# A change to a kernel

A Trainium2 kernel in Tile. Each change is traced through the code before it is run; then its result is given, and at the end why.

## The inputs

The reference program's inputs, by name, type and shape:

~~~text
x: float32 [4, 384, 64, 64]
L0_conv_ln_w: float32 [384]
L0_conv_ln_b: float32 [384]
L0_conv_in_proj_w: float32 [1536, 384]
L0_conv_conv_w: float32 [768, 1, 4]
L0_conv_conv_b: float32 [768]
L0_conv_x_proj_w: float32 [56, 768]
L0_conv_dt_w: float32 [768, 24]
L0_conv_dt_b: float32 [768]
L0_conv_A_log: float32 [768, 16]
L0_conv_D: float32 [768]
L0_conv_out_proj_w: float32 [384, 768]
L1_conv_w_qkv: float32 [1152, 384]
L1_conv_b_qkv: float32 [1152]
L1_conv_w_proj: float32 [384, 384]
L1_conv_b_proj: float32 [384]
L1_conv_rel_bias: float32 [12, 7, 7]
~~~

## The kernel

This version passes the check below. Parts that the changes do not touch are left out, as marked.

~~~python
from contextlib import ExitStack
import concourse.bass as bass
import concourse.tile as tile
from concourse import mybir
from concourse.masks import make_identity
from concourse._compat import with_exitstack
F32 = mybir.dt.float32
AF = mybir.ActivationFunctionType
ALU = mybir.AluOpType
PSUM = bass.MemoryType.PSUM
DRAM = bass.MemoryType.DRAM
P = 128
C = 384
NJ = C // P
HW = 64
L = HW * HW
DI = 768
ND = DI // P
NS = 16
NG = 4
# ... lines 21 to 23 left out
T = 256
NCHUNK = L // T
TX = 512
NXT = L // TX
# ... lines 28 to 31 left out
WS = 7
PAD = WS // 2
WP = HW + 2 * PAD
RB, CB = 8, 16
# ... lines 36 to 64 left out
):
# ... lines 66 to 70 left out
    tabled = (AF.Exp, AF.Ln, AF.Silu)
    def in_order(ins):
        if last_act[0] is not None:
# ... lines 74 to 83 left out
    def act(o, i, func, **kw):
        ins = nc.scalar.activation(o, i, func, **kw)
        return in_order(ins) if func in tabled else ins
    def load_exp_ln():
        in_order(nc.scalar.preload_act_table_set("natural_log_exp_and_others"))
    const = ctx.enter_context(tc.tile_pool(name="const", bufs=1))
    small = ctx.enter_context(tc.tile_pool(name="small", bufs=2))
    dram = ctx.enter_context(tc.tile_pool(name="dram", bufs=2, space=DRAM))
    only0 = ctx.enter_context(ExitStack())
    w0 = only0.enter_context(tc.tile_pool(name="w0", bufs=1))
    st0 = small.tile([P, NJ, NXT, 6], F32, tag="st0", name="st0_0")
    mv0 = small.tile([P, NJ, 2], F32, tag="mv0", name="mv0_0")
    with tc.tile_pool(name="x0", bufs=4) as xpool:
        for t in range(NXT):
# ... lines 98 to 101 left out
            for j in range(NJ):
                nc.vector.bn_stats(st0[:, j, t, :], xx[:, j, :])
    for j in range(NJ):
        nc.vector.bn_aggr(mv0[:, j, :], st0[:, j, :, :])
    ident = const.tile([P, P], F32, name="ident")
    make_identity(nc, ident)
    ones_c = const.tile([P, P], F32, name="ones_c")
    nc.gpsimd.memset(ones_c, 1.0 / C)
# ... lines 110 to 123 left out
    grpT = const.tile([GROUPS, C], F32, name="grpT")
    nc.gpsimd.memset(grpT, 1.0)
    for base, sign in ((0, 1), (GSZ - 1, -1)):
        nc.gpsimd.affine_select(
# ... lines 128 to 132 left out
            pattern=[[sign, C]],
            channel_multiplier=-sign * GSZ,
        )
    def load(shape, src, name, pool=w0):
        t = pool.tile(shape, F32, name=name)
        nc.sync.dma_start(t, src)
        return t
    def column(src, n, name, pool=w0):
        return load([P, n], src.rearrange("(k p) -> p k", p=P), name, pool)
    w_in = load([P, NJ, 2 * DI], in_wT.rearrange("(k p) m -> p k m", p=P), "w_in")
    w_xp = load([P, ND, NX], xp_wT.rearrange("(k p) m -> p k m", p=P), "w_xp")
    w_dt = load([DTR, DI], dt_wT, "w_dt")
    w_out = load([P, ND, C], out_wT.rearrange("(k p) m -> p k m", p=P), "w_out")
    w_cv = load([P, ND, KC], conv_w.rearrange("(k p) m -> p k m", p=P), "w_cv")
    with nc.allow_non_contiguous_dma(reason="small vectors, one element per partition"):
        lnw = column(ln_w, NJ, "lnw")
        lnb = column(ln_b, NJ, "lnb")
        cvb = column(conv_b, ND, "cvb")
        dtb = column(dt_b, ND, "dtb")
        dsk = column(d_skip, ND, "dsk")
        qkb = column(qkv_b, 3 * NJ, "qkb", const)
        pjb = column(proj_b, NJ, "pjb", const)
    nega = load([P, ND, NS], a_log.rearrange("(k p) n -> p k n", p=P), "nega")
    load_exp_ln()
    act(nega, nega, AF.Exp)
    nc.vector.tensor_scalar(nega, nega, -1.0, None, ALU.mult)
    dcv = w0.tile([P, ND, KC, P], F32, name="dcv")
    for d in range(ND):
        for k in range(KC):
            nc.vector.tensor_scalar(dcv[:, d, k, :], ident, w_cv[:, d, k : k + 1], None, ALU.mult)
    dsd = w0.tile([P, ND, P], F32, name="dsd")
    for d in range(ND):
        nc.vector.tensor_scalar(dsd[:, d, :], ident, dsk[:, d : d + 1], None, ALU.mult)
    binp = w0.tile([P, 2 * ND], F32, name="binp")
    with tc.tile_pool(name="ps_fold", bufs=1, space=PSUM) as fps:
        pb0 = fps.tile([P, 512], F32, name="pb0")
        for m in range(2 * ND):
# ... lines 170 to 174 left out
        nc.vector.tensor_copy(binp, pb0[:, : 2 * ND])
    for j in range(NJ):
        nc.vector.tensor_scalar(w_in[:, j, :], w_in[:, j, :], lnw[:, j : j + 1], None, ALU.mult)
    state = w0.tile([P, ND, NS], F32, name="state")
    xb = w0.tile([P, ND, KC - 1 + T], F32, name="xb")
    bm = dram.tile([P, NH * NK], F32, name="bm", bufs=1)
    def masked(fill):
        nc.gpsimd.memset(fill, MASKED)
        nc.sync.dma_start(
            bm.rearrange("p (h k) -> p h k", h=NH),
            fill[:, :NK].unsqueeze(1).broadcast_to([P, NH, NK]),
        )
    def biased(qi):
        with nc.allow_non_contiguous_dma(reason="rows of seven, once"):
            for h in range(NH):
# ... lines 190 to 194 left out
                src = rel_bias[h].unsqueeze(0).broadcast_to([CB, WS, WS])
                nc.sync.dma_start(dst, src)
    def group_stats(mv, gm, pool, name):
        t = {}
        def over_groups(src, tag):
            t[tag] = pool.tile([P, 512], F32, tag="mm", name=f"{tag}_{name}")
            for j in range(NJ):
                nc.tensor.matmul(
                    t[tag][:GROUPS, 0:1], grp[:, j, :], src[:, j, :],
                    start=(j == 0), stop=(j == NJ - 1),
                )
        def to_channels(g, tag):
            t[tag] = pool.tile([P, 512], F32, tag="mm", name=f"{tag}_{name}")
# ... lines 208 to 214 left out
        def deviation():
            nc.vector.tensor_copy(gm[:, :, 0], t["psmc"][:, 0:NJ])
            nc.vector.tensor_tensor(dev, mv[:, :, 0:1], gm[:, :, 0:1], ALU.subtract)
            nc.vector.tensor_tensor(dev, dev, dev, ALU.mult)
            nc.vector.tensor_tensor(dev, dev, mv[:, :, 1:2], ALU.add)
        def root():
            act(grs, t["psv"][:GROUPS, 0:1], AF.Ln, bias=eps[:GROUPS])
            act(grs, grs, AF.Exp, scale=-0.5)
        return [
            lambda: over_groups(mv[:, :, 0:1], "psm"),
            lambda: nc.vector.tensor_copy(gmean, t["psm"][:GROUPS, 0:1]),
            lambda: to_channels(gmean, "psmc"),
            deviation,
            lambda: over_groups(dev, "psv"),
            root,
            lambda: to_channels(grs, "psvc"),
            lambda: nc.vector.tensor_copy(gm[:, :, 1], t["psvc"][:, 0:NJ]),
        ]
    def layer0(x1s, mvs, gms1):
# ... lines 234 to 246 stand in the diff
                parts = group_stats(mv, gms[b], ps, f"a{b}")
                def bias():
                    nc.vector.scalar_tensor_tensor(
                        gbs[b], gms[b][:, :, 0:1], -1.0, gms[b][:, :, 1:2],
                        ALU.mult, ALU.mult,
                    )
                return parts + [bias]
            for part in group_norm(0, mv0):
                part()
            def next_batch(b, at):
                st = small.tile([P, NJ, NXT, 6], F32, tag="st0", name=f"st0_{b + 1}")
                mv = small.tile([P, NJ, 2], F32, tag="mv0", name=f"mv0_{b + 1}")
                h = {}
                def load(t, j):
                    h["x"] = w1.tile([P, TX], F32, tag="xs", name=f"xs_{b}_{t}_{j}")
                    nc.sync.dma_start(
                        h["x"], x[b + 1, j * P : (j + 1) * P, t * TX : (t + 1) * TX]
                    )
                def aggregate():
                    for j in range(NJ):
# ... lines 267 to 274 stand in the diff
                    at(end + 2 + 3 * n, part)
            def bank(tag="mm", pool=ps):
                return pool.tile([P, 2, T], F32, tag=tag, name=f"{tag}_ps")
            def normed(I, h, at):
                b, i = divmod(I, NCHUNK)
                def load():
                    h["x"] = w2.tile([P, NJ, T], F32, tag="xi", name=f"xi_{b}_{i}", bufs=3)
                    nc.sync.dma_start(
                        h["x"],
                        x[b, :, i * T : (i + 1) * T].rearrange("(k p) t -> p k t", p=P),
                    )
                def by_group():
                    h["xn"] = w2.tile([P, NJ, T], F32, tag="xn", name=f"xn_{b}_{i}", bufs=1)
                    for j in range(NJ):
                        act(
                            h["xn"][:, j, :], h["x"][:, j, :], AF.Identity,
                            scale=gms[b][:, j, 1:2], bias=gbs[b][:, j, :],
                        )
                def mean(of, key):
                    h[key] = bank()
                    for j in range(NJ):
                        nc.tensor.matmul(
                            h[key][:, 0, :], ones_c, h[of][:, j, :],
                            start=(j == 0), stop=(j == NJ - 1),
                        )
                def with_row(key, op):
                    nc.vector.tensor_tensor(
                        h["xn"], h["xn"], h[key][:, 0:1, :].broadcast_to([P, NJ, T]), op
                    )
                def square():
                    h["sq"] = w1.tile([P, NJ, T], F32, tag="sq", name=f"sq_{b}_{i}")
                    act(h["sq"], h["xn"], AF.Square)
# ... lines 307 to 320 stand in the diff
                        pb[:, k, :], w_in[:, j, m * P : (m + 1) * P], xn[:, j, :],
                        start=(j == 0), stop=(j == NJ - 1),
                    )
            def conv(pb, k, d):
                for c in range(KC):
                    nc.tensor.matmul(
                        pb[:, k, :], dcv[:, d, c, :], xb[:, d, c : c + T],
                        start=(c == 0), stop=(c == KC - 1),
                    )
            def with_bias(dst, pb, bias):
                for k in range(2):
                    act(dst[:, k, :], pb[:, k, :], AF.Identity, bias=bias[:, k : k + 1])
            def prepared(I, h, at):
                b, i = divmod(I, NCHUNK)
                def kept():
                    pad = xb[:, :, 0 : KC - 1]
                    if i:
                        nc.gpsimd.tensor_copy(pad, xb[:, :, T : T + KC - 1])
# ... lines 339 to 380 stand in the diff
                        )
                def rows():
                    xd = h["xd"] = w1.tile([NX, T], F32, tag="xd", name=f"xd_{b}_{i}")
# ... lines 384 to 400 stand in the diff
                    def project():
                        t["pb"] = bank()
                        for k in range(2):
                            nc.tensor.matmul(
                                t["pb"][:, k, :],
                                w_dt[:, (2 * q + k) * P : (2 * q + k + 1) * P],
                                h["xd"][:DTR, :], start=True, stop=True,
                            )
                    def parts():
                        t["e"] = w2.tile([P, 2, T], F32, tag="sp_e", name=f"spe_{b}_{i}_{q}")
                        t["r"] = w2.tile([P, 2, T], F32, tag="sp_r", name=f"spr_{b}_{i}_{q}")
                        for k in range(2):
                            bias = dtb[:, 2 * q + k : 2 * q + k + 1]
                            act(t["e"][:, k, :], t["pb"][:, k, :], AF.Abs, bias=bias)
                            act(t["r"][:, k, :], t["pb"][:, k, :], AF.Relu, bias=bias)
                    def exped():
                        act(t["e"], t["e"], AF.Exp, scale=-1.0)
                        act(t["pb"], t["e"], AF.Identity, bias=1.0)
# ... lines 419 to 520 stand in the diff
                    )
                    if first:
                        nc.sync.dma_start(
                            x1s[b][:, i * T : (i + 1) * T].rearrange("(k p) t -> p k t", p=P),
                            h["xo"],
                        )
                def stats():
                    if i == 0:
                        st1s[b] = small.tile([P, NJ, NCHUNK, 6], F32, tag="st1", name=f"st1_{b}")
                    for m in range(NJ):
                        nc.vector.bn_stats(st1s[b][:, m, i, :], h["xo"][:, m, :])
# ... lines 532 to 565 stand in the diff
                masked(w1.tile([P, TX], F32, tag="xs", name="fill"))
            slot_of(0)(1, mask)
            for qi in range(RB):
                slot_of(3 + qi)(40, lambda qi=qi: biased(qi))
            for b in range(NB - 1):
                for n, part in enumerate(group_stats(mvs[b], gms1[b], ps, f"b{b}")):
                    slot_of((b + 1) * NCHUNK)(SLOTS + 31 + 3 * n, part)
            def run(I, a=0, z=SLOTS):
                for slot in plan[I][a:z]:
                    for what in slot:
# ... lines 576 to 608 stand in the diff
        with ExitStack() as es:
            es.enter_context(tc.manual_schedule(engines=in_step))
            ps_l = es.enter_context(tc.tile_pool(name="ps_l", bufs=4, space=PSUM))
            ps_t = es.enter_context(tc.tile_pool(name="ps_t", bufs=2, space=PSUM))
            ps_v = es.enter_context(tc.tile_pool(name="ps_v", bufs=1, space=PSUM))
            ps = es.enter_context(tc.tile_pool(name="ps1_", bufs=1, space=PSUM))
            wt = es.enter_context(tc.tile_pool(name="wt", bufs=1))
            w2 = es.enter_context(tc.tile_pool(name="v2_", bufs=2))
            bias = wt.tile([P, NH, NK], F32, name="bias")
            w_qkv = wt.tile([P, NJ, 3 * C], F32, name="w_qkv")
            nc.sync.dma_start(w_qkv, qkv_wT.rearrange("(k p) m -> p k m", p=P))
            w_pj = wt.tile([P, NJ, C], F32, name="w_pj")
            nc.sync.dma_start(w_pj, proj_wT.rearrange("(k p) m -> p k m", p=P))
            pvb = ps_t.tile([P, 512], F32, tag="pt", name="pvb")
            for m in range(NJ):
                for j in range(NJ):
                    nc.tensor.matmul(
# ... lines 626 to 629 left out
            nc.vector.tensor_tensor(pjb, pjb, pvb[:, :NJ], ALU.add)
            vds = [dram.tile([WP, WP, C], F32, tag="vd", name=f"vd_{b}") for b in range(NB)]
            def bank(pool, tag):
                return pool.tile([P, 512], F32, tag=tag, name=f"{tag}_ps")
            def projected(b, s, h, pool=ps, tag="mm"):
# ... lines 635 to 637 left out
                xr = w2.tile([P, NJ, RB + PAD, HW], F32, tag="xr", name=f"xr_{b}_{s}")
                xn = w2.tile([P, NJ, RB + PAD, HW], F32, tag="xn", name=f"xn1_{b}_{s}", bufs=1)
# ... lines 640 to 643 left out
                q = w2.tile([P, NJ, NBLK, RB, CB], F32, tag="q", name=f"q_{b}_{s}")
                k = w2.tile([P, NJ, RW, WP], F32, tag="k", name=f"k_{b}_{s}")
                h["q"], h["k"] = q, k
                yield
                for j in range(NJ):
                    nc.vector.tensor_scalar(
                        xn[:, j, :n, :], xr[:, j, :n, :], gm[:, j, 0:1], gm[:, j, 1:2],
                        ALU.subtract, ALU.mult,
                    )
                old = 0 if s == 0 else PAD
                if s:
                    nc.sync.dma_start(k[:, :, : RW - RB, :], h["before"][:, :, RB:, :])
                for m in range(NJ):
                    for r0, r1 in ((0, PAD), (PAD, n)) if s == 0 else ((PAD, n),):
                        cols = (r1 - r0) * HW
                        pk = bank(pool, tag)
                        for j in range(NJ):
                            nc.tensor.matmul(
                                pk[:, :cols], w_qkv[:, j, C + m * P : C + (m + 1) * P],
                                xn[:, j, r0:r1, :].rearrange("p r c -> p (r c)"),
                                start=(j == 0), stop=(j == NJ - 1),
                            )
                        act(
                            k[:, m, PAD + r0 : PAD + r1, PAD : PAD + HW],
# ... lines 668 to 673 left out
                nc.gpsimd.tensor_copy(
                    new[:, :, :, 0:PAD], new[:, :, :, PAD : PAD + 1].broadcast_to(edge)
                )
                nc.gpsimd.tensor_copy(
                    new[:, :, :, PAD + HW :],
                    new[:, :, :, PAD + HW - 1 : PAD + HW].broadcast_to(edge),
                )
                if s == 0:
                    nc.gpsimd.tensor_copy(
                        k[:, :, :PAD, :], k[:, :, PAD : PAD + 1, :].broadcast_to([P, NJ, PAD, WP])
                    )
                if s == NXT - 1:
                    nc.gpsimd.tensor_copy(
                        k[:, :, PAD + n :, :],
                        k[:, :, PAD + n - 1 : PAD + n, :].broadcast_to([P, NJ, RW - PAD - n, WP]),
                    )
                for r0 in range(old, n, 2):
                    rows = min(2, n - r0)
                    pv = bank(pool, tag)
                    for j in range(NJ):
                        nc.tensor.matmul(
                            pv[: rows * HW, :C],
                            xn[:, j, r0 : r0 + rows, :].rearrange("p r c -> p (r c)"),
                            w_qkv[:, j, 2 * C :],
                            start=(j == 0), stop=(j == NJ - 1),
                        )
                    v = w2.tile([P, C], F32, tag="v", name=f"v_{b}_{s}_{r0}", bufs=3)
                    nc.vector.tensor_copy(v[: rows * HW, :], pv[: rows * HW, :C])
                    for r in range(rows):
                        img = lo + r0 + r
                        src = v[r * HW : (r + 1) * HW, :]
                        to = [img + PAD]
                        if img == 0:
                            to = list(range(PAD + 1))
                        if img == HW - 1:
                            to = list(range(PAD + img, WP))
                        for y in to:
                            nc.sync.dma_start(vd[y, PAD : PAD + HW, :], src)
                            nc.sync.dma_start(
                                vd[y, 0:PAD, :].unsqueeze(0),
                                src[0:1, :].unsqueeze(1).broadcast_to([1, PAD, C]),
                            )
                            nc.sync.dma_start(
                                vd[y, PAD + HW :, :].unsqueeze(0),
                                src[HW - 1 : HW, :].unsqueeze(1).broadcast_to([1, PAD, C]),
                            )
                    yield
                for m in range(NJ):
                    pq = bank(pool, tag)
                    for j in range(NJ):
                        nc.tensor.matmul(
                            pq, w_qkv[:, j, m * P : (m + 1) * P],
                            xn[:, j, :RB, :].rearrange("p r c -> p (r c)"),
                            start=(j == 0), stop=(j == NJ - 1),
                        )
                    nc.vector.tensor_scalar(
                        q[:, m, :, :, :].rearrange("p b r c -> p r b c"),
                        pq.rearrange("p (r b c) -> p r b c", r=RB, b=NBLK),
                        qkb[:, m : m + 1], scale, ALU.add, ALU.mult,
                    )
                    yield
            def window(b, s, bl):
                vw = w2.tile([P, 3, C], F32, tag="vw", name=f"vw_{b}_{s}_{bl}", bufs=3)
# ... lines 737 to 745 left out
            def scores(b, s, bl, m, blk):
                sg = w2.tile([P, 4, NK], F32, tag="sg", name=f"sg_{b}_{s}_{bl}_{m}", bufs=4)
                mx = w2.tile([P, 4], F32, tag="mx", name=f"mx_{b}_{s}_{bl}_{m}")
                sums = w2.tile([P, 4], F32, tag="sum", name=f"sum_{b}_{s}_{bl}_{m}", bufs=4)
                for hh in range(4):
                    pr = slice(hh * HD, (hh + 1) * HD)
                    lg = bank(ps_l, "lg")
# ... lines 753 to 758 left out
                    nc.vector.tensor_tensor_reduce(
                        sg[:, hh, :], lg[:, :NK], bias[:, 4 * m + hh, :], -1.0, BIG,
                        ALU.add, ALU.min, mx[:, hh : hh + 1],
                    )
                    act(
                        sg[:, hh, :], sg[:, hh, :], AF.Exp, scale=-1.0,
# ... lines 765 to 768 left out
            def normalised(sg, sums):
                rs = w2.tile([P, 4], F32, tag="rsum", name="rsum")
                nc.vector.reciprocal(rs, sums)
                for hh in range(4):
                    nc.gpsimd.tensor_scalar(
                        sg[:, hh, :], sg[:, hh, :], rs[:, hh : hh + 1], None, ALU.mult
                    )
            def turned_pair(sg, pair):
                pt = bank(ps_t, "pt")
                for hh in range(2):
                    for c in range(2):
                        col = (2 * hh + c) * P
                        nc.tensor.transpose(
                            pt[: KN[c], col : col + P],
                            sg[:, 2 * pair + hh, KOFF[c] : KOFF[c] + KN[c]], ident,
                        )
                t = w2.tile([P, 4, P], F32, tag="ta", name="ta", bufs=4)
# ... lines 786 to 789 left out
            def turned_rest(sg):
                pt = bank(ps_t, "pt")
                for hh in range(4):
                    nc.tensor.transpose(
                        pt[: KN[2], hh * P : (hh + 1) * P], sg[:, hh, KOFF[2] :], ident
# ... lines 795 to 813 left out
            def stripe_end(b, s, aT):
# ... lines 815 to 821 left out
                def part(m):
# ... lines 823 to 848 left out
            ahead = projected(*todo[0], stripes[0], ps_l, "lg")
# ... lines 850 to 856 left out
            def begun(n):
# ... lines 858 to 860 left out
                parts = projected(*todo[n], stripes[n])
                next(parts)
                return parts
            scored, divided, turned = None, None, None
            ahead = begun(1)
            def step():
# ... lines 867 to 869 left out
                turned = None
# ... lines 871 to 882 left out
            for n, (b, s) in enumerate(todo):
                more = n + 1 < len(todo) and todo[n + 1][1] == 0
                aT = w2.tile([P, NJ, RB, HW], F32, tag="aT", name=f"aT_{b}_{s}")
                for u in range(UNITS):
# ... lines 887 to 901 left out
                    elif u == UNITS - 1:
                        for _ in ahead:
                            pass
                        ahead = begun(n + 2)
# ... lines 906 to 909 left out
                    turned = rest()
                    divided = now
            for _ in range(3):
# ... lines 913 to 915 left out
                turned = rest()
# ... lines 917 to 932 left out
    xs = g["x"]
# ... lines 934 to 967 left out
~~~

## The check

Each version is built for the chip and then run in the instruction-level simulator with its race detector on. The run must end, and the outputs must be finite and agree with the reference within bounds. A version can fail by a data race, a semaphore race, a deadlock, NaN or inf, wrong values, a read of memory that it has not written, or a refusal by the build. The simulator fills memory that was never written with NaN and refuses most reads of bytes that still belong to an earlier tile. Tile gives a tile its slot at its first write; tiles of one tag take their slots in the order in which the code first writes them, while other ready work may be reordered; a deadlock over slots is found when the kernel is built.

## Change 1, to the kernel above

~~~diff
--- before.py
+++ after.py
@@ -234,13 +234,14 @@
         with ExitStack() as es:
             es.enter_context(tc.manual_schedule(engines=in_step))
             ps_a = es.enter_context(tc.tile_pool(name="ps_a", bufs=2, space=PSUM))
-            ps_h = es.enter_context(tc.tile_pool(name="ps_h", bufs=1, space=PSUM))
-            ps_y = es.enter_context(tc.tile_pool(name="ps_y", bufs=2, space=PSUM))
-            ps = es.enter_context(tc.tile_pool(name="ps0", bufs=3, space=PSUM))
+            ps_x = es.enter_context(tc.tile_pool(name="ps_x", bufs=1, space=PSUM))
+            ps_y = es.enter_context(tc.tile_pool(name="ps_y", bufs=1, space=PSUM))
+            ps = es.enter_context(tc.tile_pool(name="ps0", bufs=4, space=PSUM))
             bc = es.enter_context(tc.tile_pool(name="bc", bufs=4))
             w1 = es.enter_context(tc.tile_pool(name="w1", bufs=1))
             w2 = es.enter_context(tc.tile_pool(name="w2", bufs=2))
             gms, gbs, st1s = {}, {}, {}
+            dtx_ps = ps_x.tile([P, 2, T], F32, name="dtx_ps")
             def group_norm(b, mv):
                 gms[b] = small.tile([P, NJ, 2], F32, tag="gm", name=f"gm_a{b}")
                 gbs[b] = small.tile([P, NJ, 1], F32, tag="gb", name=f"gb_a{b}")
@@ -267,8 +268,8 @@
                         nc.vector.bn_aggr(mv[:, j, :], st[:, j, :, :])
                 for n in range(NJ * NXT):
                     t, j = divmod(n, NJ)
-                    at(24 * n + 17, lambda t=t, j=j: load(t, j))
-                    at(24 * n + 29, lambda t=t, j=j: nc.vector.bn_stats(st[:, j, t, :], h["x"]))
+                    at(24 * n + 14, lambda t=t, j=j: load(t, j))
+                    at(24 * n + 26, lambda t=t, j=j: nc.vector.bn_stats(st[:, j, t, :], h["x"]))
                 end = 24 * NJ * NXT + 24
                 at(end, aggregate)
                 for n, part in enumerate(group_norm(b + 1, mv)):
@@ -307,14 +308,14 @@
                 def root():
                     act(h["var"][:, 0, :], h["var"][:, 0, :], AF.Ln, bias=eps)
                     act(h["var"][:, 0, :], h["var"][:, 0, :], AF.Exp, scale=-0.5)
-                at(20, load)
-                at(30, by_group)
-                at(31, lambda: mean("xn", "mu"))
-                at(32, lambda: with_row("mu", ALU.subtract))
-                at(34, square)
-                at(35, lambda: mean("sq", "var"))
-                at(37, root)
-                at(38, lambda: with_row("var", ALU.mult))
+                at(12, load)
+                at(22, by_group)
+                at(24, lambda: mean("xn", "mu"))
+                at(26, lambda: with_row("mu", ALU.subtract))
+                at(30, square)
+                at(31, lambda: mean("sq", "var"))
+                at(34, root)
+                at(35, lambda: with_row("var", ALU.mult))
             def in_proj(pb, k, m, xn):
                 for j in range(NJ):
                     nc.tensor.matmul(
@@ -339,42 +340,44 @@
                     else:
                         nc.gpsimd.memset(pad, 0.0)
                     h["xc"], h["sz"], h["dt"], h["pb"] = [], [], [], {}
-                def pair(key, first, tile):
+                def pair(key, slots, tile):
                     def one(k):
                         if k == 0:
                             h["pb"][key] = bank()
                         tile(h["pb"][key], k)
-                    at(first, lambda: one(0))
-                    at(first + 1, lambda: one(1))
-                at(0, kept)
-                for p in range(ND // 2):
+                    for k in range(2):
+                        at(slots[k], lambda k=k: one(k))
+                at(-11, kept)
+                for p, (x, c, z) in enumerate((
+                    ((-10, -9, -6), (1, 2, 5), (9, 10, 13)),
+                    ((-6, -5, -2), (3, 4, 7), (12, 13, 16)),
+                    ((-4, -3, 0), (7, 8, 11), (15, 16, 19)),
+                )):
                     d = 2 * p
-                    pair(("x", p), 3 * p, lambda pb, k, d=d: in_proj(pb, k, d + k, h["xn"]))
-                    at(3 * p + 3, lambda p=p, d=d: with_bias(
+                    pair(("x", p), x, lambda pb, k, d=d: in_proj(pb, k, d + k, h["xn"]))
+                    at(x[2], lambda p=p, d=d: with_bias(
                         xb[:, d : d + 2, KC - 1 :], h["pb"][("x", p)], binp[:, d : d + 2]
                     ))
                     def conv_out(p=p, d=d):
                         c = w2.tile([P, 2, T], F32, tag="xc", name=f"xc_{b}_{i}_{d}", bufs=6)
                         with_bias(c, h["pb"][("c", p)], cvb[:, d : d + 2])
                         h["xc"].append(c)
-                    pair(("c", p), 11 + 3 * p, lambda pb, k, d=d: conv(pb, k, d + k))
-                    at(14 + 3 * p, conv_out)
+                    pair(("c", p), c, lambda pb, k, d=d: conv(pb, k, d + k))
+                    at(c[2], conv_out)
                     def z_out(p=p, d=d):
-                        z = w2.tile([P, 2, T], F32, tag="sz", name=f"sz_{b}_{i}_{d}", bufs=5)
+                        z = w2.tile([P, 2, T], F32, tag="sz", name=f"sz_{b}_{i}_{d}", bufs=6)
                         with_bias(z, h["pb"][("z", p)], binp[:, ND + d : ND + d + 2])
                         h["sz"].append(z)
-                    pair(
-                        ("z", p), 20 + 2 * p,
-                        lambda pb, k, d=d: in_proj(pb, k, ND + d + k, h["xn"]),
-                    )
-                    at(23 + 2 * p, z_out)
+                    pair(("z", p), z, lambda pb, k, d=d: in_proj(pb, k, ND + d + k, h["xn"]))
+                    at(z[2], z_out)
                 def burst():
                     for t in h["xc"] + h["sz"]:
                         act(t, t, AF.Silu)
                     load_exp_ln()
-                def x_proj():
-                    h["pd"] = bank()
-                    for d in range(ND):
+                def x_proj(ds):
+                    if ds[0] == 0:
+                        h["pd"] = bank()
+                    for d in ds:
                         nc.tensor.matmul(
                             h["pd"][:NX, 0, :], w_xp[:, d, :], h["xc"][d // 2][:, d % 2, :],
                             start=(d == 0), stop=(d == ND - 1),
@@ -384,17 +387,17 @@
                     nc.scalar.copy(xd, h["pd"][:NX, 0, :])
                     rows = dram.tile([2 * NS, T], F32, tag="bcrows", name=f"bcrows_{b}_{i}")
                     nc.sync.dma_start(rows, xd[DTR:NX, :])
-                    h["bc"] = []
-                    for g in range(NS // NG):
-                        both = []
-                        for tag, r0 in (("B", 0), ("C", NS)):
-                            t = bc.tile([P, NG, T], F32, tag=tag, name=f"{tag}_{b}_{i}_{g}")
-                            src = rows[r0 + g * NG : r0 + (g + 1) * NG, :]
-                            nc.sync.dma_start(t, src.unsqueeze(0).broadcast_to([P, NG, T]))
-                            both.append(t)
-                        h["bc"].append(both)
-                at(29, burst)
-                at(30, x_proj)
+                    h["B"], h["C"] = [], []
+                    for tag in "BBBCBCCC":
+                        g = len(h[tag])
+                        t = bc.tile([P, NG, T], F32, tag=tag, name=f"{tag}_{b}_{i}_{g}")
+                        r0 = g * NG + (NS if tag == "C" else 0)
+                        src = rows[r0 : r0 + NG, :]
+                        nc.sync.dma_start(t, src.unsqueeze(0).broadcast_to([P, NG, T]))
+                        h[tag].append(t)
+                at(26, burst)
+                at(28, lambda: x_proj((0, 1, 2)))
+                at(29, lambda: x_proj((3, 4, 5)))
                 at(32, rows)
                 def softplus(q, first):
                     t = {}
@@ -419,102 +422,114 @@
                     def logged():
                         t["dt"] = w2.tile([P, 2, T], F32, tag="dt", name=f"dt_{b}_{i}_{q}", bufs=4)
                         act(t["dt"], t["pb"], AF.Ln)
+                    def lost():
+                        nc.vector.scalar_tensor_tensor(
+                            t["pb"], t["pb"], -1.0, t["e"], ALU.add, ALU.subtract
+                        )
+                        nc.vector.tensor_tensor(t["pb"], t["r"], t["pb"], ALU.subtract)
                     def added():
-                        pb, dt = t["pb"], t["dt"]
-                        nc.vector.scalar_tensor_tensor(
-                            pb, pb, -1.0, t["e"], ALU.add, ALU.subtract
-                        )
-                        nc.vector.tensor_tensor(pb, t["r"], pb, ALU.subtract)
-                        nc.vector.tensor_tensor(dt, dt, pb, ALU.add)
-                        h["dt"].append(dt)
+                        nc.vector.tensor_tensor(t["dt"], t["dt"], t["pb"], ALU.add)
+                        h["dt"].append(t["dt"])
                     at(first, project)
-                    at(first + 2, parts)
-                    at(first + 3, exped)
-                    at(first + 4, logged)
-                    at(first + 5, added)
-                for q in range(ND // 2):
-                    softplus(q, 33 + 3 * q)
-            def driven(I, d, g, h):
-                b, i = divmod(I, NCHUNK)
-                if g == 0:
-                    h["dtx"] = w2.tile([P, T], F32, tag="dtx", name=f"dtx_{b}_{i}_{d}")
-                    nc.gpsimd.tensor_tensor(
-                        h["dtx"], h["dt"][d // 2][:, d % 2, :], h["xc"][d // 2][:, d % 2, :],
-                        ALU.mult,
-                    )
-                db = w2.tile([P, NG, T], F32, tag="db", name=f"db_{b}_{i}_{d}_{g}", bufs=3)
+                    at(first + 3, parts)
+                    at(first + 4, exped)
+                    at(first + 5, logged)
+                    at(first + 6, lost)
+                    at(first + 7, added)
+                for q, first in enumerate((34, 36, 46)):
+                    softplus(q, first)
+            dbs, das = {}, {}
+            def dt_x(I, d, h):
+                h["dtx"][d] = w2.tile([P, T], F32, tag="dtx", name=f"dtx_{I}_{d}")
                 nc.gpsimd.tensor_tensor(
-                    db, h["dtx"].unsqueeze(1).broadcast_to([P, NG, T]), h["bc"][g][0], ALU.mult
-                )
-                return db
-            def scan(I, d, g, h, db, y, ahead):
-                dt = h["dt"][d // 2][:, d % 2, :]
-                ct = h["bc"][g][1]
-                hp = ps_h.tile([P, 2, T], F32, tag="hp", name="hp")
-                hv = w2.tile([P, 2, T], F32, tag="hv", name="hv")
-                hs = w2.tile([P, 2, T], F32, tag="hs", name="hs", bufs=4)
-                for half, to in ((0, hp), (1, hs)):
-                    da = ps_a.tile([P, 2, T], F32, tag="da", name="da")
-                    n = g * NG + 2 * half
+                    h["dtx"][d], h["dt"][d // 2][:, d % 2, :], h["xc"][d // 2][:, d % 2, :],
+                    ALU.mult,
+                )
+            def dt_x_copied(d, h):
+                nc.scalar.copy(dtx_ps[:, d % 2, :], h["dtx"][d])
+            def driven(I, m, h, eng):
+                d, g = divmod(m, NS // NG)
+                db = w2.tile([P, NG, T], F32, tag="db", name=f"db_{I}_{m}", bufs=5)
+                dtx = dtx_ps[:, d % 2, :] if eng is nc.vector else h["dtx"][d]
+                eng.tensor_tensor(
+                    db, dtx.unsqueeze(1).broadcast_to([P, NG, T]), h["B"][g], ALU.mult
+                )
+                dbs[I, m] = db
+            def decay(I, m, half, h):
+                d, g = divmod(m, NS // NG)
+                da = ps_a.tile([P, 2, T], F32, tag="da", name="da")
+                for k in range(2):
+                    n = g * NG + 2 * half + k
+                    act(da[:, k, :], h["dt"][d // 2][:, d % 2, :], AF.Exp, scale=nega[:, d, n : n + 1])
+                das[I, m, half] = da
+            def scans(I, m, half, hs):
+                d, g = divmod(m, NS // NG)
+                da = das.pop((I, m, half))
+                for k in range(2):
+                    j = 2 * half + k
+                    n = g * NG + j
+                    nc.vector.tensor_tensor_scan(
+                        hs[:, j, :], da[:, k, :], dbs[I, m][:, j, :],
+                        state[:, d, n : n + 1] if I % NCHUNK else 0.0,
+                        ALU.mult, ALU.add,
+                    )
+            def with_c(I, m, h, hs):
+                d, g = divmod(m, NS // NG)
+                nc.gpsimd.tensor_copy(state[:, d, g * NG : (g + 1) * NG], hs[:, :, T - 1])
+                nc.gpsimd.tensor_tensor(hs, hs, h["C"][g], ALU.mult)
+            def summed(I, m, h, hs):
+                d, g = divmod(m, NS // NG)
+                if d % 2 == 0 and g == 0:
+                    h["yt"][d // 2] = ps_y.tile([P, 2, 2, P], F32, tag="y", name="y")
+                y = h["yt"][d // 2]
+                for k in range(NG):
+                    first = g == 0 and k == 0
+                    last = g == NS // NG - 1 and k == NG - 1
+                    for half in range(2):
+                        nc.tensor.matmul(
+                            y[:, d % 2, half, :], hs[:, k, half * P : (half + 1) * P], ident,
+                            is_transpose=True, start=(first and half == 0 and d % 2 == 0),
+                            stop=(last and half == 1 and d % 2 == 1), skip_group_check=True,
+                        )
+            def turn(I, p, h, at, s):
+                def out():
+                    h["ys", p] = w2.tile([P, 2, 2, P], F32, tag="ys", name=f"ys_{I}_{p}")
+                    nc.scalar.copy(h["ys", p], h["yt"][p])
+                def back():
+                    h["y", p] = bank()
                     for k in range(2):
-                        act(da[:, k, :], dt, AF.Exp, scale=nega[:, d, n + k : n + k + 1])
-                    for k in range(2):
-                        nc.vector.tensor_tensor_scan(
-                            to[:, k, :], da[:, k, :], db[:, 2 * half + k, :],
-                            state[:, d, n + k : n + k + 1] if I % NCHUNK else 0.0,
-                            ALU.mult, ALU.add,
-                        )
-                        if half == 1 and k == 0:
-                            nc.vector.tensor_copy(state[:, d, n - 2 : n], hp[:, :, T - 1])
-                            nc.vector.tensor_tensor(hv, hp, ct[:, 0:2, :], ALU.mult)
-                    ahead()
-                def with_c():
-                    nc.gpsimd.tensor_copy(state[:, d, n : n + 2], hs[:, :, T - 1])
-                    nc.gpsimd.tensor_tensor(hs, hs, ct[:, 2:4, :], ALU.mult)
-                def summed(t):
-                    for k in range(2):
-                        first = g == 0 and t is hv and k == 0
-                        last = g == NS // NG - 1 and t is hs and k == 1
+                        y = h["y", p][:, k, :]
                         for half in range(2):
                             nc.tensor.matmul(
-                                y[:, half, :], t[:, k, half * P : (half + 1) * P], ident,
-                                is_transpose=True, start=(first and half == 0),
-                                stop=(last and half == 1), skip_group_check=True,
+                                y[:, half * P : (half + 1) * P], h["ys", p][:, k, half, :], ident,
+                                is_transpose=True, start=(k == 0 and half == 0), stop=False,
+                                skip_group_check=True,
                             )
-                return with_c, lambda: summed(hv), lambda: summed(hs)
-            def turned(I, d, h, yt):
-                ys = w2.tile([P, 2, P], F32, tag="ys", name=f"ys_{I}_{d}")
-                nc.scalar.copy(ys, yt)
-                y = bank()[:, 0, :]
-                for half in range(2):
-                    nc.tensor.matmul(
-                        y[:, half * P : (half + 1) * P], ys[:, half, :], ident,
-                        is_transpose=True, start=(half == 0), stop=False,
-                        skip_group_check=True,
-                    )
-                nc.tensor.matmul(
-                    y, dsd[:, d, :], h["xc"][d // 2][:, d % 2, :], start=False, stop=True,
-                    skip_group_check=True,
-                )
-                return I, d, h, y
-            def gated(I, d, h, y):
-                yg = w2.tile([P, T], F32, tag="yg", name=f"yg_{I}_{d}", bufs=ND + 1)
-                nc.vector.tensor_tensor(yg, y, h["sz"][d // 2][:, d % 2, :], ALU.mult)
-                h["yg"].append(yg)
+                        nc.tensor.matmul(
+                            y, dsd[:, 2 * p + k, :], h["xc"][p][:, k, :], start=False,
+                            stop=(k == 1), skip_group_check=True,
+                        )
+                def gated():
+                    yg = w2.tile([P, 2, T], F32, tag="yg", name=f"yg_{I}_{p}", bufs=4)
+                    nc.vector.tensor_tensor(yg, h["y", p], h["sz"][p], ALU.mult)
+                    h["yg"].append(yg)
+                at(s, out)
+                at(s + 1, back)
+                at(s + 4, gated)
             def out_proj(I, h, at):
                 b, i = divmod(I, NCHUNK)
-                def tiles(first, ms):
-                    if ms[0] == first:
+                def tile_part(m, ds):
+                    first = m // 2 * 2
+                    if m == first and ds[0] == 0:
                         h["po", first] = bank()
-                    for m in ms:
-                        for d in range(ND):
-                            nc.tensor.matmul(
-                                h["po", first][:, m - first, :], w_out[:, d, m * P : (m + 1) * P],
-                                h["yg"][d], start=(d == 0), stop=(d == ND - 1),
-                            )
+                    for d in ds:
+                        nc.tensor.matmul(
+                            h["po", first][:, m - first, :], w_out[:, d, m * P : (m + 1) * P],
+                            h["yg"][d // 2][:, d % 2, :], start=(d == 0), stop=(d == ND - 1),
+                        )
                 def residual(first, n):
                     if first == 0:
-                        h["xo"] = w2.tile([P, NJ, T], F32, tag="xo", name=f"xo_{b}_{i}")
+                        h["xo"] = w2.tile([P, NJ, T], F32, tag="xo", name=f"xo_{b}_{i}", bufs=1)
                     nc.vector.tensor_tensor(
                         h["xo"][:, first : first + n, :], h["po", first][:, :n, :],
                         h["x"][:, first : first + n, :], ALU.add,
@@ -532,34 +547,39 @@
                     if i == NCHUNK - 1:
                         for m in range(NJ):
                             nc.vector.bn_aggr(mvs[b][:, m, :], st1s[b][:, m, :, :])
-                at(8, lambda: tiles(0, (0,)))
-                at(9, lambda: tiles(0, (1,)))
-                at(10, lambda: tiles(2, (2,)))
-                at(12, lambda: residual(0, 2))
-                at(13, lambda: residual(2, 1))
-                at(29, stats)
-            def turn(I, d, h, at, s):
-                def back():
-                    h["y"] = turned(I, d, h, h["yt"][d])
-                at(s, back)
-                at(s + 2, lambda: gated(*h["y"]))
+                for n, slot in enumerate((17, 18, 19, 20, 22, 23)):
+                    m, part = divmod(n, 2)
+                    at(slot, lambda m=m, part=part: tile_part(m, range(3 * part, 3 * part + 3)))
+                at(26, lambda: residual(0, 2))
+                at(28, lambda: residual(2, 1))
+                at(30, stats)
             STEPS = NB * NCHUNK
-            steps = [{"yg": [], "yt": {}} for _ in range(STEPS)]
+            steps = [{"yg": [], "yt": {}, "dtx": {}} for _ in range(STEPS)]
             SLOTS = 2 * ND * NS // NG
             plan = [[[] for _ in range(SLOTS)] for _ in range(STEPS + 3)]
             def slot_of(I):
                 def at(s, what):
                     plan[I + s // SLOTS][s % SLOTS].append(what)
                 return at
-            normed(0, steps[0], slot_of(-2))
+            driven_at = (
+                (-4, 0), (-1, 1), (1, 1), (2, 1), (4, 0), (7, 1), (8, 0), (10, 1),
+                (12, 0), (15, 1), (17, 1), (18, 1), (20, 0), (22, 1), (24, 0), (26, 1),
+                (26, 1), (26, 1), (30, 0), (33, 1), (36, 0), (39, 1), (40, 0), (43, 1),
+            )
+            dt_x_at = (-5, 2, 10, 18, 22, 34)
             for I in range(STEPS):
                 h = steps[I]
-                for d in range(ND):
-                    turn(I, d, h, slot_of(I), (d + 1) * (SLOTS // ND) + 4)
+                for p in range(ND // 2):
+                    turn(I, p, h, slot_of(I), (p + 1) * (SLOTS // 3) + 4)
                 out_proj(I, h, slot_of(I + 1))
                 prepared(I, h, slot_of(I - 1))
-                if I:
-                    normed(I, h, slot_of(I - 2))
+                normed(I, h, slot_of(I - 2))
+                for d, slot in enumerate(dt_x_at):
+                    slot_of(I)(slot, lambda I=I, d=d, h=h: dt_x(I, d, h))
+                    slot_of(I)(slot + 2, lambda d=d, h=h: dt_x_copied(d, h))
+                for m, (slot, vector) in enumerate(driven_at):
+                    eng = nc.vector if vector else nc.gpsimd
+                    slot_of(I)(slot, lambda I=I, m=m, h=h, eng=eng: driven(I, m, h, eng))
                 if I % NCHUNK == 0 and I + NCHUNK < STEPS:
                     next_batch(I // NCHUNK, slot_of(I))
             def mask():
@@ -576,33 +596,31 @@
                         what()
             run(-2)
             run(-1)
-            work = [(I, d, g) for I in range(STEPS) for d in range(ND) for g in range(NS // NG)]
-            AHEAD = 2
-            dbs = [driven(*w, steps[w[0]]) for w in work[:AHEAD]]
-            before = []
-            for n, (I, d, g) in enumerate(work):
-                slots = iter(range(2 * (n % (SLOTS // 2)), SLOTS))
-                def ahead():
-                    s = next(slots)
-                    run(I, s, s + 1)
-                if g == 0:
-                    steps[I]["yt"][d] = ps_y.tile([P, 2, P], F32, tag="y", name="y")
-                if before:
-                    before[0][0]()
-                if n + AHEAD < len(work):
-                    nxt = work[n + AHEAD]
-                    dbs.append(driven(*nxt, steps[nxt[0]]))
-                if before:
-                    before[0][1]()
-                if len(before) > 1:
-                    before.pop()[2]()
-                before.insert(
-                    0, scan(I, d, g, steps[I], dbs.pop(0), steps[I]["yt"][d], ahead)
-                )
-            before[0][0]()
-            before[0][1]()
-            before[1][2]()
-            before[0][2]()
+            M = ND * NS // NG
+            halves = [(I, m, half) for I in range(STEPS) for m in range(M) for half in range(2)]
+            decay(*halves[0], steps[0])
+            behind = []
+            for n in range(STEPS * M):
+                I, m = divmod(n, M)
+                hs = w2.tile([P, NG, T], F32, tag="hs", name=f"hs_{I}_{m}", bufs=5)
+                for half in range(2):
+                    if 2 * n + half + 1 < len(halves):
+                        nxt = halves[2 * n + half + 1]
+                        decay(*nxt, steps[nxt[0]])
+                    if half == 0:
+                        if behind:
+                            with_c(*behind[-1])
+                        ready = len(behind) - 1
+                        if ready == 1 and behind[0][1] % (2 * NS // NG) == 0:
+                            ready = 0
+                        for _ in range(ready):
+                            summed(*behind.pop(0))
+                    scans(I, m, half, hs)
+                    run(I, 2 * m + half, 2 * m + half + 1)
+                behind.append((I, m, steps[I], hs))
+            with_c(*behind[-1])
+            for what in behind:
+                summed(*what)
             run(STEPS)
     def layer1(x1s, mvs, gms):
         scale = HD**-0.5
~~~

### Trace

1. The hunks in order.
 - Pools: `ps_h` goes, `ps_x` (1) arrives, `ps_y` 2 to 1, `ps` 3 to 4. `dtx_ps` is one fixed PSUM tile.
 - `next_batch`: the `xs` load and `bn_stats` move from 17/29 to 14/26.
 - `normed`: load 20 to 12, by_group 30 to 22, the rest to 24..35.
 - `prepared`: new slots from -11 on; `sz` bufs 5 to 6; `x_proj` is split; B and C loads go in the order BBBCBCCC.
 - `softplus`: split into `lost` and `added`, starting at 34, 36, 46.
 - Scan path: `dt_x`, `dt_x_copied`, `driven`, `decay`, `scans`, `with_c`, `summed`; `db` bufs 5, `hs` bufs 5, `hv` gone.
 - `turn`: works per pair; `ys` and `yg` are wider.
 - `out_proj`: tiles move from 8..10 to 17..23, residuals from 12/13 to 26/28, stats 30; `xo` bufs 1.
 - Plan and driver loop: rewritten.

2. PSUM. Every tile is [P, 2, 256] F32 or equal, 2048 bytes, one bank. 2 + 1 + 1 + 4 = 8 banks, which is all of them.

3. SBUF. Growth in `w2`: `sz` +2, `db` +8, `hs` 8 to 20 (+12), `hv` -4, `yg` +1, `ys` +2, `xo` -3, net +18 KiB. Printed tiles, taking NX = 56 and KC = 4:
 - w0: about 54752 bytes
 - bc: 32768
 - w1: 6144
 - w2: 111616 (xi 9, xn 3, xc 12, sz 12, sp_e and sp_r 8, dt 8, dtx 2, db 20, hs 20, yg 8, ys 4, xo 3 KiB)
 - const and small: near 6900

 Sum about 212180, against the about 208 KiB that the Trainium skill's SBUF page gives as usable. It seems to fit, but some const and small tiles and constants are left out, so this stays a tight estimate and not a finding.

4. Is `dtx_ps` overwritten too early? Copies fall at -3, 4, 12, 20, 24, 36. Half 0: d=0 is last read by the vector engine at slot 2 (m=3), d=2 is copied at 12 and last read at 18, d=4 is copied at 24 and last read at 33, and the next step's d=0 is copied at 45. Half 1: d=1 is last read at 10, d=3 copied at 20 and read to 26, d=5 copied at 36 and read to 43, next copy at 52. Each copy comes later. Vector reads one PSUM and one SBUF operand, which is legal; gpsimd takes `h["dtx"][d]` from SBUF, which it must.

5. Is `dt` ready? `added` runs at 41, 43 and 53, that is -7, -5 and 5. `dt_x` for d=0 at -5 and for d=4 at 22 come after q=0 and q=2. The decays of d=4 start near slot 31. This closes.

6. `db`, five buffers: m=16 and m=17 at slot 26 need m=11 and m=12, whose scans were issued by slots 23 and 25. m=5 at 7 needs m=0, scanned by slot 1. This closes. `hs`: at n=11 the tiles 8, 9, 10, 11 are live, four of five.

7. `ps_y` with one buffer. At n=10 `behind[0][1]` is 8, a multiple of 8, so `ready = 0`; at n=11 tiles 8 and 9 are summed, before slot 22. `out` of pair 0 reads the old tile at slot 20, and m=7 was summed at n=9. For pair 2, m=23 is summed at n=25 (slot 2), `out` is at 52 = slot 4, and the new m=0 at n=27. This closes. The single `start` clears the written bits of the whole bank, so later quarters overwrite first and then add, as the Trainium skill's PSUM page describes.

8. Tag `mm`, four buffers. At slot 38 q0 (34..41), q1 (36..43), y (37..40) and x0 (38..42) are live; in a group-statistics step a fifth joins (psmc 37..40 or psv 38..41). Is that a cycle? The PE write of x0 waits for `gated` at 40 on vector, whose PE input was issued at 37. The scans before it need `hs` of m=15, summed at n=17 (slot 34), and decays from ACT, which use no later PE result. PE stalls, then continues. No cycle here.

9. Tags B and C: the next step's B0 is loaded at 32 while m=20 reads the old B0 at 36 and m=23 reads B3 at 43. The new B0 is first used at 44. The DMA queue waits but the releases depend on nothing behind it. BBBCBCCC matches the release order.

10. `xc` and `sz`, six buffers: `xc[2]` is written at 11 and last read by `back` at slot 5 of the step after its own, before reuse at 11. `sz[2]` is written at 19 and last read at slot 8. `yg` has four tiles, three live through 22, and the next at 24. `xn`, one buffer: last z projection at slot 16, rewritten at 22. These close.

11. `xi`: `h["x"] = w2.tile(..., tag="xi", ..., bufs=3)`, unchanged. `normed(I, h, slot_of(I - 2))` with `at(12, load)` writes it at step I-2 slot 12. The last reader is `residual(2, 1)`, now `at(28, ...)` under `slot_of(I + 1)`, which reads `h["x"][:, first : first + n, :]`. Life: three steps and 16 slots. Formerly load 20 and residual 13 gave three steps less 7 slots, so three buffers sufficed.

12. First trip: x of 0 is loaded in plan[-2], x of 1 in plan[-1], x of 2 in plan[0]. x of 3 is loaded in plan[1] slot 12. All three buffers are held; x of 0 is released by `residual(2, 1)` in plan[1] slot 28. Does anything before slot 28 need x of 3? `by_group` at 22 reads `h["x"]`; `mean("xn", "mu")` at 24 reads that; `with_row("mu", ALU.subtract)` at 26 is a vector instruction needing the mean. The releasing residual at 28 is a later vector instruction.

13. Could this be only a stall, as in step 8? There the release did not depend on the blocked work. Here the chain is load of x3, by_group, mean, with_row, then residual(2) behind it on vector, then the load. A second loop closes through ACT: decays emitted after `by_group` feed the scans before slot 28. The context is `tc.manual_schedule(engines=in_step)`; the value of `in_step` is left out. If it holds vector, ACT or PE in written order, the loop is closed, though PE alone would not hold back `po` (17..23).

14. Forecast: the riskiest point is not the new PSUM path, which closes by slot counts, but the unchanged `bufs=3` on `xi` against a lifetime now longer than three steps. With the compute engines kept in written order, the wait for x3's buffer can never be met, and the cycle appears at build time in step 1. What could rescue it is only an unseen `in_step` that lets vector and ACT reorder. The tight SBUF total ranks second. A deadlock is expected.

Verdict before the run: it deadlocks (chance of passing: 12 in 100).

### Result

The version deadlocked.

~~~text
DeadlockException: Deadlock detected!
Tile xi_0_3_1595 (needed by I-1596, InstDMACopy from kernel.py::283) is waiting for a slot of tag 'xi' of pool 'w2' (bufs=3); all of that tag's slots are held by xi_0_0_338, xi_0_1_433, xi_0_2_787.
Tile xs_0_1_0_2040 (needed by I-2041, InstDMACopy from kernel.py::263) is waiting for a slot of tag 'xs' of pool 'w1' (bufs=1); all of that tag's slots are held by xs_0_0_2_1624.
If the tiles on a line above must be live at the same time, raise bufs= for their tag or give some of them another tag.
  line 982, in kernel: with _tile.TileContext(nc) as tc:
~~~

## Trying a fix

Steps 11 to 13 found this: xi_0_3 waits while xi_0_0, xi_0_1 and xi_0_2 hold all of `bufs=3`, because load moved to 12 and residual to 28. The xs_0_1_0 line is likely fallout, its `bn_stats` queued behind stalled scans. A repair needs a fourth buffer, paid for elsewhere.

~~~diff
--- before.py
+++ after.py
@@ -280,5 +280,5 @@
                 b, i = divmod(I, NCHUNK)
                 def load():
-                    h["x"] = w2.tile([P, NJ, T], F32, tag="xi", name=f"xi_{b}_{i}", bufs=3)
+                    h["x"] = w2.tile([P, NJ, T], F32, tag="xi", name=f"xi_{b}_{i}", bufs=4)
                     nc.sync.dma_start(
                         h["x"],
@@ -603,5 +603,5 @@
             for n in range(STEPS * M):
                 I, m = divmod(n, M)
-                hs = w2.tile([P, NG, T], F32, tag="hs", name=f"hs_{I}_{m}", bufs=5)
+                hs = w2.tile([P, NG, T], F32, tag="hs", name=f"hs_{I}_{m}", bufs=4)
                 for half in range(2):
                     if 2 * n + half + 1 < len(halves):
~~~

Three steps and 16 slots fit four `xi` buffers: x4 loads in plan[2], after x0's release in plan[1]. That adds 3 KiB; `hs` at four returns 4 KiB, so the estimate falls from 212180 to 211156. At most four `hs` tiles live: m=12 reuses m=8, summed at n=11. At the slot 38 bank stall, m=16 is already summed, so scans reach `gated` at 40. Unseen allocations or another hidden wait remain the risk. Chance of passing: 76 in 100.

The patched version passed the check.

The run confirms both edits together: the deadlock is gone, though the patched version was not run on a chip. The patch cures the fault and adds no explicit ordering; it gives up the fifth `hs` tile, so each `hs` tile waits for the last use of the one four back instead of five. "A repair needs a fourth buffer" is too strong: both residuals ordered before `by_group` at 22, with the tile parts at 22 and 23 moved ahead of them, would by the same reasoning also free the slot; that was not run. Whether `xi` at four fits with `hs` at five was not tested; the space total remains an estimate.

## Why change 1 failed

A slot is freed only after its tile's last access, so where a tile waits for that slot and the engine is kept in written order, no work queued ahead of that access may need the waiting tile. The code and the result give this rule. Before the change the load stood at 20 and the residual at 13: 144 - 7 slots of life, now 144 + 16. The old residual therefore came before the load that needed its buffer.

On a chip. The build stops while the instructions are being ordered, so no program exists and nothing reaches a chip.

The trace in hindsight. The forecast was right, and steps 11 to 13 decided it. Step 13 rested on the left-out value of `in_step`, and its "vector, ACT or PE" is too wide: both loops reach `residual(2, 1)` only through the order on vector. With ACT or PE alone in order that residual could run, since its `po` is issued by slot 23; so step 14's "vector and ACT" also asks for more than a rescue needs. The result shows that enough order was kept to close a cycle. The `xs` line fits the loop through ACT, because the `bn_stats` that holds it up (step 1, slot 26) is written before the `with_row` of the same slot. The trace did not foresee the `xs` wait. Step 3's tight SBUF total, which assumed NX and KC, stays an estimate: by the printed sizes the patched version needs 1 KiB less than the failing one.

To carry over. When a rescheduling moves a tile's load earlier or its last read later, recount its life in whole steps against `bufs`, and check whether work ordered before the releasing read needs the tile that is waiting.
